# A change to a kernel

A Trainium2 kernel in raw Bass. Each change is traced through the code before it is run; then its result is given, and at the end why.

## The inputs

From the reference program:

~~~python
kernel_name = 'mk_lm_tower_d1_tok_ids1024_r4_0f86dd'
~~~

The reference program's inputs, by name, type and shape:

~~~text
x: int32 [2, 2048]
L0_tok_weight: float32 [256, 50257]
L0_tok_bias: float32 [256]
L0_attn_norm_g: float32 [256]
L0_attn_norm_b: float32 [256]
L0_attn_Wq: float32 [256, 1024]
L0_attn_Wkv: float32 [256, 2048]
L0_attn_q_scale: float32 [64]
L0_attn_k_scale: float32 [64]
L0_attn_null_kv: float32 [16, 4, 64]
L0_attn_Wout: float32 [1024, 256]
L0_ffn_gate_w: float32 [8, 256]
L0_ffn_lb_bias: float32 [8]
L0_ffn_w1: float32 [8, 256, 256]
L0_ffn_w2: float32 [8, 256, 256]
L0_ffn_cfc: float32 [256, 256]
L0_ffn_cproj: float32 [256, 256]
~~~

## The kernel

This version passes the check below. Parts that the changes do not touch are left out, as marked.

~~~python
import concourse.bass as bass
from concourse import mybir
from contextlib import ExitStack
def lm_tower_kernel(nc, x, table, tok_bias, norm_g, norm_b, Wq, Wkv, q_scale, k_scale, null_kv, Wout,
                    gate_w, lb_bias, w1, w2, cfc, cproj, out):
    fp32, fp16, bf16 = mybir.dt.float32, mybir.dt.float16, mybir.dt.bfloat16
    i32, u32 = mybir.dt.int32, mybir.dt.uint32
    ALU = mybir.AluOpType
    ACT = mybir.ActivationFunctionType
    AX = mybir.AxisListType
    NB, N = x.shape
    V, D = table.shape
    DH = q_scale.shape[0]
    H = Wq.shape[1] // DH
    NN = null_kv.shape[1] // 2
    E, HF = w1.shape[0], w1.shape[2]
    C = D // 128
    FC = HF // 128
    T = N // 128
    G = 4
    GW = G * 128
    NG = T // G
    NP = H // 2
    NK = N + NN
    TK = T + 1
    PG = T // 2 + 1
    EA = E + 1
    PAIRS = NB * NP
    start = 2.0 ** -0.5
    SLOPE = [start * start ** i for i in range(H)]
    QK_SCALE = 8.0
    LN_EPS = 1e-5
    NEG = -1e30
    ROWS = (64, 0)
    SPAN = (slice(0, 65), slice(0, 128))
    blocks = []
    for ig in range(NG):
        for jt in range(G * ig + G + 1):
            rows = 128 if jt < G * ig + G else NN
            blocks.append((ig, jt, rows, max(128 * (jt - G * ig) - NN, 0)))
# ... lines 41 to 46 stand in the diff
        widths = [512] * a + ([256, 258] if it % G == G - 1 else [128 * (it % G) + 128 + NN])
        k0 = 0
        for c, w in enumerate(widths):
            units.append((it, c, k0, w, c == len(widths) - 1))
            k0 += w
    UNITS = len(units)
# ... lines 53 to 67 stand in the diff
    def embed(b, t0, step):
# ... lines 69 to 81 stand in the diff
        for s in range(TK):
            s0 = t0 + step * s
            at(s0, "proj", t, s)
# ... lines 85 to 101 stand in the diff
            at(s0, "scores_a", t, n)
            at(s0 + 0.6, "max", t, n)
            if n in last_unit:
                ig = last_unit.index(n)
                at(s0 + 0.9, "shift", t, ig)
                at(s0 + 1.7, "turn_shift", t, ig)
                at(s0 + 2.3, "keep_shift", t, ig)
                at(s0 + 2.4, "put_shift", t, ig)
# ... lines 110 to 138 stand in the diff
                at(s + 3.5 + 0.8 * (u % 2), "store_y", b, u)
                at(s + 5.4 + 0.8 * (u % 2), "logits", b, u)
# ... lines 141 to 158 left out
    at(-46, "null_sum")
    at(-45, "null_root")
# ... lines 161 to 182 stand in the diff
    at(PAIR * (PAIRS - 1) + 1, "load_experts")
    gate(NB - 1, TAIL + 1, 4.5)
# ... lines 185 to 189 left out
    for _, _, kind, which in plan:
        if kind in SHARED:
# ... lines 192 to 195 left out
    with ctx:
        def sb(name, shape, dt=fp32):
            return ctx.enter_context(nc.sbuf_tensor(name, shape, dt))
        def sem(name):
            return ctx.enter_context(nc.semaphore(name))
        ident = sb("ident", [128, 128])
        ident16 = sb("ident16", [128, 128], fp16)
        mask_a = sb("mask_a", [128, 128 + NN], bf16)
        pos = sb("pos", [128, WR], fp16)
        tab_l = sb("tab_l", [128, 2, 512], bf16)
        tab_r = sb("tab_r", [128, 2, WR], bf16)
        key0 = sb("key0", [128, T, SLOTS])
        tab_k = sb("tab_k", [128, 2, T, SLOTS])
# ... lines 209 to 214 stand in the diff
        iota8 = sb("iota8", [128, E])
        bias_bc = sb("bias_bc", [128, D])
        g_col = sb("g_col", [128, C])
        b_col = sb("b_col", [128, C])
        scl = sb("scl", [128, DH])
# ... lines 220 to 225 left out
        xT = sb("xT", [128, C, NK])
        xnT = sb("xnT", [128, C, N])
        xs = sb("xs", [128, 4, D])
        xn = sb("xn", [128, 2, D])
        stats = sb("stats", [128, 4, 6])
        mv = sb("mv", [128, 3, NB, T, 2])
# ... lines 232 to 241 stand in the diff
        rnorm = sb("rnorm", [128, 2, 4])
        tqk = sb("tqk", [128, 2, 512])
        blk = sb("blk", [128, 2, 1152], fp16)
        STK, LOW, VT = 2 * NK, 2 * NK, TK * 2 * DH
        arena = [sb(f"arena{i}", [128, STK + LOW + VT]) for i in range(2)]
        stk = [a[:, 0:STK].bitcast(fp16).rearrange("p (z a n) -> p z a n", z=2, a=2) for a in arena]
        low = [a[:, STK:STK + LOW].bitcast(fp16).rearrange("p (z a n) -> p z a n", z=2, a=2) for a in arena]
        vt = [a[:, STK + LOW:].rearrange("p (t z d) -> p t z d", z=2, d=DH) for a in arena]
# ... lines 250 to 255 left out
        mk = sb("mk", [128, 2, G, SLOTS])
        rowmax = sb("rowmax", [128, 2, G])
# ... lines 258 to 269 stand in the diff
        GATE = EA * (C * HF + FC * D)
        lg, lgb, top, topi_, topf, oh0, oh1, sig = [
# ... lines 272 to 276 left out
        def bank(b):
            return ps[:, b, :]
        def bank16(b):
            return ps[:, b, :].bitcast(fp16)
        A0, S0, O0, M0 = 0, 2, 4, 6
        c_par = sem("c_par")
        e_par = sem("e_par")
        c_pool = sem("c_pool")
# ... lines 285 to 299 stand in the diff
        xt_out = sem("xt_out")
        wqkv_in = [sem(f"wqkv_in{i}") for i in range(2)]
        wo_in = [sem(f"wo_in{i}") for i in range(2)]
        nv_in = [sem(f"nv_in{i}") for i in range(2)]
        proj_done = sem("proj_done")
        sq_ready = sem("sq_ready")
        v_read = sem("v_read")
        p_read = sem("p_read")
# ... lines 308 to 320 stand in the diff
        ta_done = sem("ta_done")
        nk_in = sem("nk_in")
        low_in = [sem(f"low_in{i}") for i in range(PG)]
        tab_ready = sem("tab_ready")
        a_ready = sem("a_ready")
        a_read = sem("a_read")
        max_ready = sem("max_ready")
        aug_ready = sem("aug_ready")
        aug_tr = sem("aug_tr")
        aug_kept = sem("aug_kept")
# ... lines 331 to 333 left out
        exp_done = sem("exp_done")
# ... lines 335 to 341 stand in the diff
        yt_out = sem("yt_out")
# ... lines 343 to 348 left out
        h2_ready = sem("h2_ready")
# ... lines 350 to 356 stand in the diff
            if n > 0:
                eng.wait_ge(s, n)
        def shared_of(kind, *which):
            return bank(M0 + shared[(kind, which)][0] % 2)
# ... lines 361 to 364 left out
        def _(sp):
# ... lines 366 to 380 left out
            wo_v = Wout.rearrange("(n p) d -> n p d", p=128)
            def load_proj(t):
                p, r = t % NP, t % 2
                need(sp, proj_done, TK * (t - 1))
                sp.dma_start(wqkv[:, r, :, 0:128], wq_v[:, :, p, :]).then_inc(wqkv_in[r], 16)
                sp.dma_start(wqkv[:, r, :, 128:256], wkv_v[:, :, 0, p, :]).then_inc(wqkv_in[r], 16)
# ... lines 387 to 401 stand in the diff
                sp.dma_start(vt[r][0:NN, 0, :, :], nv[:, p, :, 1, :]).then_inc(nv_in[r], 16)
            def copy_low(t, g):
                r = t % 2
                sp.wait_ge(ta_done, PG * t + g + 1)
                if g == 0:
                    sp.wait_ge(nk_in, t + 1)
# ... lines 408 to 433 left out
            for _, _, kind, which in plan:
# ... lines 435 to 438 left out
                elif kind == "null_v":
                    null_v(*which)
                elif kind == "copy_low":
# ... lines 442 to 449 stand in the diff
                    store(*which)
            sp.wait_ge(stored, 16 * NB * NG)
        @block.gpsimd
        def _(pool):
            n = [0]
            def made(ins):
                n[0] += 1
                ins.then_inc(c_pool, 1)
                pool.wait_ge(c_pool, n[0])
            made(pool.memset(ident[:, :], 0.0))
# ... lines 460 to 466 stand in the diff
                pool.indirect_dma_start(h[:, b, u, :], None, table[:, :],
                                        bass.IndirectOffsetOnAxis(ap=idx[:, b, u:u + 1], axis=0),
                                        bounds_check=V - 1, oob_is_err=False).then_inc(gathered[b * T // 2 + u // 2], 16)
            def constants():
                made(pool.memset(mask_a[:, :], 0.0))
# ... lines 472 to 477 stand in the diff
                                        pattern=[[1, 128]], channel_multiplier=-1))
                ok = dict(allow_small_or_imprecise_dtypes=True)
                made(pool.iota(key_pos[:, :], pattern=[[128, TK]], base=-128 * (T - G), channel_multiplier=1, **ok))
# ... lines 481 to 493 left out
                pool.tensor_tensor(null_sq[:, :], null_k[:, :], null_k[:, :], ALU.mult).then_inc(null_sq_ready, 1)
            def null_root():
                pool.wait_ge(null_n_ready, 1)
                pool.tensor_scalar(null_n[:, :], null_n[:, :], 1e-24, None, ALU.max).then_inc(null_r_ready, 1)
                pool.wait_ge(null_r_ready, 1)
                pool.tensor_tensor(null_n[:, :], null_n[:, :], minus_half[0:H * NN, 0:1], ALU.pow).then_inc(null_r_ready, 1)
            def root(k, b, e):
# ... lines 501 to 507 stand in the diff
                n = TK * t + s
                rows, c0 = (128, 0) if s < T else (NN, 2)
                pool.wait_ge(ssq_ready, n + 1)
                pool.tensor_scalar(nsq[0:rows, s % 2, c0:4], ssq[0:rows, s % 2, c0:4], 1e-24, None, ALU.max).then_inc(nsq_ready, 1)
# ... lines 512 to 550 stand in the diff
                if kind == "constants":
# ... lines 552 to 558 left out
                elif kind in ("root1", "root2", "root3"):
# ... lines 560 to 569 stand in the diff
                act.wait_ge(null_turned, 1)
                nc.scalar.activation(null_ka[:, :], shared16_of("null_turn")[:, 0:H * NN], ACT.Copy).then_inc(null_ready, 1)
            def store_x(b, u):
# ... lines 573 to 578 stand in the diff
                                                bias=b_col[:, c:c + 1], scale=g_col[:, c:c + 1])
                last.then_inc(xt_out, 1)
            def square(t, s):
                n = TK * t + s
                rows, c0 = (128, 0) if s < T else (NN, 128)
                p = shared_of("proj", t, s)
                act.wait_ge(proj_done, n + 1)
                need(act, ssq_ready, n - 1)
# ... lines 587 to 596 stand in the diff
                                         tqk[:, g % 2, :].rearrange("p (z e d) -> p z e d", z=2, d=DH), ACT.Copy).then_inc(hi_ready, 1)
                else:
                    nc.scalar.activation(blk[0:NN, g % 2, 512:768].rearrange("p (e z d) -> p e z d", z=2, d=DH)[:, :, 1, :],
                                         tqk[0:NN, g % 2, 256:384].rearrange("p (e d) -> p e d", d=DH), ACT.Copy).then_inc(hi_ready, 1)
            def keep(t, g):
                r = t % 2
                src = shared16_of("turn", t, g)
# ... lines 604 to 608 left out
                else:
                    nc.scalar.activation(stk[r][:, 1, :, N:NK], src[:, 512:1024].rearrange("p (a n) -> p a n", a=2)[:, :, 0:NN],
                                         ACT.Copy).then_inc(ta_done, 1)
                if g == 0:
                    p = t % NP
                    act.wait_ge(ta_done, PG * t + 1)
# ... lines 615 to 623 stand in the diff
                if n >= PB:
                    on_dve, count = summed[n - PB]
# ... lines 626 to 644 stand in the diff
                                     shared_of("turn_y", b, u)[:, 0:C * 128].rearrange("p (c n) -> p c n", c=C),
                                     ACT.Copy).then_inc(yt_out, 1)
            def sigmoid(b):
                act.wait_ge(lg_ready, T * (b + 1))
                nc.scalar.activation(sig[:, :, :], lg[:, :, :], ACT.Exp, scale=-1.0).then_inc(ex_ready, 1)
# ... lines 650 to 655 left out
            for _, _, kind, which in plan:
# ... lines 657 to 660 left out
                elif kind == "high":
# ... lines 662 to 671 stand in the diff
                    store_y(*which)
# ... lines 673 to 679 left out
        def _(dve):
# ... lines 681 to 685 left out
            def link(ins):
                dve.wait_ge(chain, step(ins))
# ... lines 688 to 731 left out
            def ssq_(t, s):
                n = TK * t + s
                rows, c0 = (128, 0) if s < T else (NN, 2)
                dve.wait_ge(sq_ready, n + 1)
                need(dve, nsq_ready, n - 1)
                nc.vector.tensor_reduce(ssq[0:rows, s % 2, c0:4], sq[0:rows, s % 2, 64 * c0:256].rearrange("p (a d) -> p a d", d=DH),
# ... lines 738 to 752 stand in the diff
                    nc.vector.tensor_tensor(
                        blk[:, g % 2, DH:960].rearrange("p (z e d) -> p z e d", z=2, d=DH)[:, :, 0:7:2, :],
                        tqk[:, g % 2, :].rearrange("p (z e d) -> p z e d", z=2, d=DH),
                        blk[:, g % 2, :].rearrange("p (z e d) -> p z e d", z=2, d=DH)[:, :, 0:7:2, :],
                        ALU.subtract).then_inc(blk_ready, 1)
                else:
                    b2 = blk[0:NN, g % 2, 512:768].rearrange("p (e z d) -> p e z d", z=2, d=DH)
                    nc.vector.tensor_tensor(b2[:, :, 0, :], tqk[0:NN, g % 2, 256:384].rearrange("p (e d) -> p e d", d=DH),
                                            b2[:, :, 1, :], ALU.subtract).then_inc(blk_ready, 1)
# ... lines 762 to 769 stand in the diff
                    nc.vector.tensor_tensor_reduce(bank(A0 + hd)[:, 0:w], bank(A0 + hd)[:, 0:w], tab, 1.0, NEG, ALU.add, ALU.max,
                                                   mx[:, hd, it, c:c + 1]).then_inc(a_read, 1)
            def shift(t, ig):
                k = NG * t + ig
                its = slice(G * ig, G * ig + G)
                dve.wait_ge(a_read, 2 * (UNITS * t + last_unit[ig] + 1))
# ... lines 776 to 780 left out
                nc.vector.tensor_tensor(aug[:, k % 2, :, :], tab_g[:, :, its], rowmax[:, :, :], ALU.subtract).then_inc(aug_ready, 1)
            def keep_shift(t, ig):
# ... lines 783 to 785 left out
                    dve.wait_ge(aug_in[(k - 2) % NG], 32 * ((k - 2) // NG + 1))
# ... lines 787 to 822 stand in the diff
                dve.wait_ge(xt_ready, NB * T)
                need(dve, yt_ready, b * T + 2 * e - 2)
                for u in (2 * e, 2 * e + 1):
                    nc.vector.tensor_scalar(xs[:, u % 4, :], h[:, b, u, :], mv[:, 2, b, u, 0:1], rstd[:, 2, b, u:u + 1],
                                            ALU.subtract, ALU.mult).then_inc(y_ready, 1)
# ... lines 828 to 860 left out
            def add_y(b, m, k):
# ... lines 862 to 865 left out
                for s in range(2):
                    u = G * ig + 2 * k + s
                    last = nc.vector.scalar_tensor_tensor(out=h[:, b, u, :], in0=bank(A0 + n % 2)[:, s * D:s * D + D],
                                                          scalar=wmoe[:, b, u, e:e + 1], in1=h[:, b, u, :], op0=ALU.mult, op1=ALU.add)
                last.then_inc(h2_added, 1)
            for _, _, kind, which in plan:
# ... lines 872 to 877 left out
                elif kind == "add_o":
# ... lines 879 to 886 stand in the diff
                    unit(*which)
                elif kind == "low":
# ... lines 889 to 912 left out
        def _(pe):
            mm = nc.tensor.matmul
            tr = nc.tensor.transpose
            def shared_bank(kind, *which):
                k = shared[(kind, which)][0]
                if k >= 2:
                    before, count = shared_users[k - 2]
                    pe.wait_ge(RELEASE[before], count)
                return M0 + k % 2
# ... lines 922 to 963 left out
            def scores_a(t, n):
                it, c, k0, w, diag = units[n]
# ... lines 966 to 969 left out
                for i in range(2):
                    half = slice(DH * i, DH * i + DH)
                    mm(bank(A0 + i)[:, 0:w], l[half, 0, i, 128 * it:128 * it + 128], l[half, 1, i, k0:k0 + w],
                       start=True, stop=True).then_inc(a_ready, 1)
            def turn_shift(t, ig):
                k = NG * t + ig
                pe.wait_ge(aug_ready, k + 1)
# ... lines 977 to 983 stand in the diff
                    pe.wait_ge(aug_in[ig], 32 * (t + 1))
                    pe.wait_ge(ta_done, PG * t + min(2 * ig + 3, PG))
                    pe.wait_ge(nk_in, t + 1)
                    for g in range(min(2 * ig + 3, PG)):
                        pe.wait_ge(low_in[g], (64 if g < PG - 1 else 32) * (t + 1))
# ... lines 989 to 997 left out
                last = mm(dst[0:rows, 0:w], l[SPAN[hd], 1, hd, j], l[SPAN[hd], 0, hd, q], start=False, stop=not diag)
                if diag:
                    mw = min(128 - m0, w)
# ... lines 1001 to 1030 stand in the diff
                for c in range(C):
                    last = tr(bank(k)[:, c * 128:c * 128 + 128], xs[:, u % 4, c * 128:c * 128 + 128], ident[:, :])
                last.then_inc(yt_ready, 1)
            def logits(b, u):
                pe.wait_ge(yt_out, T * b + u + 1)
                k = shared_bank("logits", b, u)
                for c in range(C):
                    last = mm(bank(k)[:, 0:E], yT[b][:, c, 128 * u:128 * u + 128], gw[:, c, :], start=(c == 0), stop=(c == C - 1))
                last.then_inc(gate_ready, 1)
            def first(b, m):
                n = EA * NG * b + m
                e, ig = divmod(m, NG)
# ... lines 1043 to 1049 stand in the diff
                for f in range(FC):
                    for c in range(C):
                        last = mm(bank(S0 + 2 * (n % 2) + f), w1s[:, e, c, f * 128:f * 128 + 128], yT[b][:, c, ig * GW:ig * GW + GW],
                                  start=(c == 0), stop=(c == C - 1))
                last.then_inc(h1_ready, 1)
# ... lines 1055 to 1119 left out
~~~

## The check

Each version is built for the chip and then run in the instruction-level simulator with its race detector on. The run must end, and the outputs must be finite and agree with the reference within bounds. A version can fail by a data race, a semaphore race, a deadlock, NaN or inf, wrong values, a read of memory that it has not written, or a refusal by the build. The simulator fills memory that was never written with NaN and refuses most reads of bytes that still belong to an earlier tile.

## Change 1, to the kernel above

~~~diff
--- before.py
+++ after.py
@@ -41,6 +41,8 @@
     BLKS = len(blocks)
     PAIR = 2 * BLKS
     last_block = [max(m for m in range(BLKS) if blocks[m][0] == ig) for ig in range(NG)]
+    def block_of(m):
+        return (m % 2, *blocks[m // 2])
     units = []
     for it in range(T):
         a = it // G
@@ -53,15 +55,20 @@
     SLOTS = NG + 1
     last_unit = [max(n for n in range(UNITS) if units[n][0] // G == ig) for ig in range(NG)]
     WR = 512 + NN
-    def side(m):
-        return m % 2 if blocks[m % BLKS][0] else 0
     PB = 6
-    DVE_SUMS = ()
+    AB = 3
+    DVE_SUMS = ((NG - 1, 1),)
     summed, so_far = [], [0, 0]
     for n in range(PAIRS * PAIR):
-        on_dve = blocks[n % BLKS][0] in DVE_SUMS
-        so_far[on_dve] += 1
+        hd, ig, jt, _, _ = block_of(n % PAIR)
+        on_dve = (ig, hd) in DVE_SUMS
+        adds = jt > 0 or ig == 0
+        so_far[on_dve] += adds
         summed.append((on_dve, so_far[on_dve]))
+    for n in range(PAIRS * PAIR):
+        hd, ig, jt, _, _ = block_of(n % PAIR)
+        if jt == 0 and ig > 0:
+            summed[n] = summed[n + 2]
     plan = []
     def at(time, kind, *which):
         plan.append((round(time, 4), len(plan), kind, which))
@@ -69,13 +76,13 @@
         for e in range(T // 2):
             s = t0 + step * e
             at(s, "embed", b, e)
-            at(s + 1.0, "root1", b, e)
-            at(s + 2.0, "norm1", b, e)
-            at(s + 3.4, "root2", b, e)
-            at(s + 4.4, "norm2", b, e)
+            at(s + 0.6, "root1", b, e)
+            at(s + 1.8, "norm1", b, e)
+            at(s + 2.4, "root2", b, e)
+            at(s + 3.6, "norm2", b, e)
             for u in (2 * e, 2 * e + 1):
-                at(s + 5.4 + 0.8 * (u % 2), "turn_x", b, u)
-                at(s + 5.9 + 0.8 * (u % 2), "store_x", b, u)
+                at(s + 4.6 + 0.8 * (u % 2), "turn_x", b, u)
+                at(s + 5.1 + 0.8 * (u % 2), "store_x", b, u)
     def project(t, t0, step):
         at(t0 - 60, "load_proj", t)
         at(t0 + 40, "load_out", t)
@@ -85,17 +92,16 @@
             at(s0 + 0.5, "square", t, s)
             at(s0 + 1.2, "ssq", t, s)
             at(s0 + 1.3, "inv_norm", t, s)
-            at(s0 + 2.9, "unit", t, s)
-            at(s0 + 3.0, "scale_k", t, s)
+            at(s0 + 2.6, "unit", t, s)
             if s == 0:
-                at(s0 + 3.1, "null_v", t)
+                at(s0 + 2.7, "null_v", t)
             if s % 2 == 1 or s == T:
                 g = s // 2
-                at(s0 + 4.2, "high", t, g)
-                at(s0 + 5.0, "low", t, g)
-                at(s0 + 6.0, "turn", t, g)
-                at(s0 + 6.5, "keep", t, g)
-                at(s0 + 6.6, "copy_low", t, g)
+                at(s0 + 3.5, "high", t, g)
+                at(s0 + 4.3, "low", t, g)
+                at(s0 + 5.3, "turn", t, g)
+                at(s0 + 5.8, "keep", t, g)
+                at(s0 + 5.9, "copy_low", t, g)
     def maxima(t, t0, step):
         for n in range(UNITS):
             s0 = t0 + step * n
@@ -110,29 +116,24 @@
     wout_from = [-1000.0]
     def attend(t, t0):
         for m in range(PAIR):
-            s0 = t0 + m - 0.9 * (m % 2)
-            at(s0, "scores", t, m)
-            at(s0 + 0.5, "exp", t, m)
-            at(s0 + 1.4, "sum_p", t, m)
+            at(t0 + m - 0.9 * (m % 2), "scores", t, m)
+            at(t0 + m - 0.9 * (m % 2) + 0.5, "exp", t, m)
+            at(t0 + m - 0.9 * (m % 2) + 1.4, "sum_p", t, m)
             at(t0 + (m | 1) + 1.9, "values", t, m)
-        for hd in range(2):
-            for ig in range(NG):
-                e0 = t0 + ((hd * BLKS + last_block[ig]) | 1)
-                at(e0 + 2.4, "keep_o", t, hd, ig)
-                at(e0 + 2.6, "sums", t, hd, ig)
-                at(e0 + 3.1, "keep_l", t, hd, ig)
-                at(e0 + 3.2, "turn_l", t, hd, ig)
-                at(e0 + 6.0, "inv_l", t, hd, ig)
-                for k in range(G):
-                    w0 = max(e0 + 6.3, wout_from[0] + 2)
-                    wout_from[0] = w0
-                    at(w0, "wout", t, hd, ig, k)
-                    at(w0 + 0.6, "add_o", t, hd, ig, k)
+        for ig in range(NG):
+            e0 = t0 + 2 * last_block[ig] + 1
+            at(e0 + 2.6, "sums", t, ig)
+            at(e0 + 3.2, "divide", t, ig)
+            for k in range(G):
+                w0 = max(e0 + 5.3, wout_from[0] + 2)
+                wout_from[0] = w0
+                at(w0, "wout", t, ig, k)
+                at(w0 + 0.6, "add_o", t, ig, k)
     def gate(b, t0, step):
         for e in range(T // 2):
             s = t0 + step * e
             at(s, "norm3", b, e)
-            at(s + 1.0, "root3", b, e)
+            at(s + 0.8, "root3", b, e)
             at(s + 2.0, "norm_y", b, e)
             for u in (2 * e, 2 * e + 1):
                 at(s + 3.0 + 0.8 * (u % 2), "turn_y", b, u)
@@ -161,22 +162,18 @@
     at(-44, "null_unit")
     at(-43, "null_turn")
     at(-42, "null_keep")
-    at(-30, "tables", 0)
-    project(0, -44, 1.6)
-    maxima(0, -17, 0.9)
+    project(0, -45, 1.6)
+    maxima(0, -20, 0.9)
     for t in range(1, PAIRS):
-        project(t, PAIR * (t - 1) + 1.6, 3.2)
-        at(PAIR * t - 66.5 if t > 1 else 27, "tables", t)
-        if t > 1:
-            maxima(t, PAIR * t - 59.5, 1.85)
-        else:
-            maxima(t, 32, 1.75)
+        project(t, PAIR * t - 70, 5.0)
+        maxima(t, PAIR * t - 34, 1.85)
     for t in range(PAIRS):
+        at(PAIR * t - 38 if t else -25, "tables", t)
         attend(t, PAIR * t)
     for b in range(1, NB):
         for u in range(T):
             at(PAIR * (b * NP - 4) + BLKS + 3 + 2.4 * u, "gather", b, u)
-        embed(b, PAIR * (b * NP - 2) + 50, 3.8)
+        embed(b, PAIR * (b * NP - 1) - 62, 10)
     for b in range(NB - 1):
         gate(b, PAIR * (PAIRS - 1) + 2, 4.5)
     TAIL = PAIR * PAIRS + 14
@@ -209,6 +206,7 @@
         tab_g = sb("tab_g", [128, 2, T])
         mask_b = sb("mask_b", [128, 128], bf16)
         slopes = sb("slopes", [128, H])
+        back = sb("back", [128, H])
         key_pos = sb("key_pos", [128, TK])
         btab = sb("btab", [128, H, TK])
         group_pos = sb("group_pos", [128, T])
@@ -232,10 +230,8 @@
         var = sb("var", [128, 3, NB, T])
         rstd = sb("rstd", [128, 3, NB, T])
         minus_half = sb("minus_half", [128, 4])
-        eps = sb("eps", [128, 2])
         wqkv = sb("wqkv", [128, 2, C, 3 * 128])
-        wo = sb("wo", [128, 2, 2, D])
-        raw = sb("raw", [128, 2, 256])
+        wo = sb("wo", [128, 2, D])
         sq = sb("sq", [128, 2, 256])
         ssq = sb("ssq", [128, 2, 4])
         nsq = sb("nsq", [128, 2, 4])
@@ -258,12 +254,10 @@
         aug = sb("aug", [128, 2, 2, G], fp16)
         augs = sb("augs", [2 * G, 2, 128], fp16)
         probs = sb("probs", [128, PB, GW])
-        acc = sb("acc", [128, 2, GW])
-        ones = sb("ones", [128, 32])
+        acc = sb("acc", [128, AB, GW])
+        ones = sb("ones", [128, DH])
         otf = sb("otf", [128, 2, GW])
-        l_row = low[1][96:97, 0, 0, 0:4 * GW].bitcast(fp32).rearrange("o (z n) -> o z n", z=2)
-        l_col = sb("l_col", [128, 2, G])
-        rl = sb("rl", [128, 2, G])
+        rl = sb("rl", [128, GW])
         null_k, null_sq = [arena[1][0:H * NN, DH * i:DH * i + DH] for i in range(2)]
         k_scl = arena[1][:, 4 * DH:5 * DH]
         null_blk = arena[1][0:H * NN, 2 * DH:3 * DH].bitcast(fp16).rearrange("p (a d) -> p a d", a=2)
@@ -285,15 +279,15 @@
         c_dve = sem("c_dve")
         null_sq_ready = sem("null_sq_ready")
         null_n_ready = sem("null_n_ready")
-        null_r_ready = sem("null_r_ready")
         null_u_ready = sem("null_u_ready")
         null_turned = sem("null_turned")
+        nsq_ready = sem("nsq_ready")
+        var_eps = [sem(f"var_eps{i}") for i in range(3)]
         null_ready = sem("null_ready")
         chain = sem("chain")
         idx_in = sem("idx_in")
         gathered = [sem(f"gathered{i}") for i in range(NB * T // 2)]
         var_ready = [sem(f"var_ready{i}") for i in range(3)]
-        var_eps = [sem(f"var_eps{i}") for i in range(3)]
         rstd_ready = [sem(f"rstd_ready{i}") for i in range(3)]
         x_ready = sem("x_ready")
         xt_ready = sem("xt_ready")
@@ -308,13 +302,11 @@
         sum_dve = sem("sum_dve")
         sum_pool = sem("sum_pool")
         l_ready = sem("l_ready")
-        l_read = sem("l_read")
-        l_in = [sem(f"l_in{i}") for i in range(2)]
+        rl_ready = sem("rl_ready")
         ssq_ready = sem("ssq_ready")
-        nsq_ready = sem("nsq_ready")
         rnorm_ready = sem("rnorm_ready")
         qk_read = sem("qk_read")
-        scaled = sem("scaled")
+        null_r_ready = sem("null_r_ready")
         hi_ready = sem("hi_ready")
         blk_ready = sem("blk_ready")
         tr_done = sem("tr_done")
@@ -335,7 +327,6 @@
         pv_done = sem("pv_done")
         o_read = sem("o_read")
         w_ready = sem("w_ready")
-        rl_ready = sem("rl_ready")
         w_added = sem("w_added")
         y_ready = sem("y_ready")
         yt_ready = sem("yt_ready")
@@ -350,7 +341,7 @@
         h2_added = sem("h2_added")
         stored = sem("stored")
         NPAR = 8
-        RELEASE = {"proj": p_read, "sums": l_read, "turn_shift": aug_kept, "wout": w_added, "turn": ta_done,
+        RELEASE = {"proj": p_read, "sums": rl_ready, "turn_shift": aug_kept, "wout": w_added, "turn": ta_done,
                    "turn_x": xt_out, "turn_y": yt_out, "logits": lg_ready, "null_turn": null_ready}
         POOL_FIRST, POOL_ALL = [0], [0]
         def need(eng, s, n):
@@ -387,15 +378,8 @@
                 sp.dma_start(wqkv[:, r, :, 256:384], wkv_v[:, :, 1, p, :]).then_inc(wqkv_in[r], 16)
             def load_out(t):
                 p, r = t % NP, t % 2
-                need(sp, w_ready, 2 * T * (t - 1))
-                for hd in range(2):
-                    for half in (slice(0, DH), slice(DH, 128)):
-                        sp.dma_start(wo[half, r, hd, :], wo_v[p, DH * hd:DH * hd + DH, :]).then_inc(wo_in[r], 16)
-            def turn_l(t, hd, ig):
-                o = (2 * t + hd) * NG + ig
-                sp.wait_ge(l_read, o + 1)
-                need(sp, rl_ready, o - 1)
-                sp.dma_start(l_col[:, o % 2, :], l_row[:, o % 2, :]).then_inc(l_in[o % 2], 16)
+                need(sp, w_ready, T * (t - 1))
+                sp.dma_start(wo[:, r, :], wo_v[p, :, :]).then_inc(wo_in[r], 16)
             def null_v(t):
                 p, r = t % NP, t % 2
                 sp.wait_ge(v_read, TK * t + 1)
@@ -442,8 +426,6 @@
                     copy_low(*which)
                 elif kind == "put_shift":
                     put_shift(*which)
-                elif kind == "turn_l":
-                    turn_l(*which)
                 elif kind == "load_experts":
                     load_experts()
                 elif kind == "store":
@@ -460,7 +442,6 @@
             made(pool.affine_select(out=ident[:, :], in_=ident[:, :], compare_op=ALU.not_equal, fill=1.0, base=0,
                                     pattern=[[-1, 128]], channel_multiplier=1))
             made(pool.memset(minus_half[:, :], -0.5))
-            made(pool.memset(eps[:, :], LN_EPS))
             made(pool.tensor_copy(ident16[:, :], ident[:, :]))
             POOL_FIRST[0] = n[0]
             def gather(b, u):
@@ -472,6 +453,7 @@
                 made(pool.memset(mask_b[:, :], 0.0))
                 for i in range(H):
                     made(pool.memset(slopes[:, i:i + 1], SLOPE[i]))
+                    made(pool.memset(back[:, i:i + 1], -SLOPE[i] * WR))
                 made(pool.affine_select(out=mask_a[:, :], in_=mask_a[:, :], compare_op=ALU.is_ge, fill=NEG, base=NN,
                                         pattern=[[-1, 128 + NN]], channel_multiplier=1))
                 made(pool.affine_select(out=mask_b[:, :], in_=mask_b[:, :], compare_op=ALU.is_ge, fill=NEG, base=0,
@@ -501,7 +483,7 @@
                 n = b * T // 2 + e + 1
                 us = slice(2 * e, 2 * e + 2)
                 pool.wait_ge(var_ready[k], n)
-                pool.tensor_tensor(var[:, k, b, us], mv[:, k, b, us, 1], eps[:, :], ALU.add).then_inc(var_eps[k], 1)
+                pool.tensor_scalar(var[:, k, b, us], mv[:, k, b, us, 1], LN_EPS, None, ALU.add).then_inc(var_eps[k], 1)
                 pool.wait_ge(var_eps[k], n)
                 pool.tensor_tensor(rstd[:, k, b, us], var[:, k, b, us], minus_half[:, 0:2], ALU.pow).then_inc(rstd_ready[k], 1)
             def inv_norm(t, s):
@@ -512,39 +494,24 @@
                 pool.wait_ge(nsq_ready, n + 1)
                 need(pool, qk_read, n - 1)
                 pool.tensor_tensor(rnorm[0:rows, s % 2, c0:4], nsq[0:rows, s % 2, c0:4], minus_half[0:rows, c0:4], ALU.pow).then_inc(rnorm_ready, 1)
-            def scale_k(t, s):
-                g, rows = s // 2, 128 if s < T else NN
-                k = tqk[0:rows, g % 2, 256 + 128 * (s % 2):384 + 128 * (s % 2)]
-                pool.wait_ge(qk_read, TK * t + s + 1)
-                k = k.rearrange("p (a d) -> p a d", a=2)
-                pool.tensor_tensor(k, k, scl[0:rows, :].unsqueeze(1).to_broadcast([rows, 2, DH]), ALU.mult).then_inc(scaled, 1)
-            def tables(t):
-                need(pool, a_read, 2 * UNITS * t)
-                need(pool, aug_ready, NG * t)
-                for hd in range(2):
-                    slope = slopes[:, 2 * (t % NP) + hd:2 * (t % NP) + hd + 1]
-                    pool.tensor_scalar(tab_l[:, hd, :], pos[:, 0:512], slope, None, ALU.mult).then_inc(tab_ready, 1)
-                    pool.tensor_scalar(tab_r[:, hd, :], pos[:, :], -float(WR), slope, ALU.add, ALU.mult).then_inc(tab_ready, 1)
-                    pool.tensor_scalar(tab_k[:, hd, :, :], key0[:, :, :], slope, None, ALU.mult).then_inc(tab_ready, 1)
-                    pool.tensor_scalar(tab_g[:, hd, :], group_pos[:, :], slope, None, ALU.mult).then_inc(tab_ready, 1)
-                pool.wait_ge(tab_ready, 10 * t + 8)
-                for hd in range(2):
-                    pool.tensor_tensor(tab_r[:, hd, WR - 128 - NN:], tab_r[:, hd, WR - 128 - NN:], mask_a[:, :], ALU.add).then_inc(tab_ready, 1)
             def sum_p(t, m):
                 n = PAIR * t + m
-                ig, jt, rows, c0 = blocks[m % BLKS]
-                o = (2 * t + m // BLKS) * NG + ig
+                hd, ig, jt, rows, c0 = block_of(m)
                 on_dve, count = summed[n]
-                if on_dve:
+                if on_dve or (ig > 0 and jt == 0):
                     return
-                a = acc[0:rows, o % 2, c0:GW]
+                i = 2 * (NG * t + ig) + hd
+                a = acc[0:rows, i % AB, c0:GW]
+                p = probs[0:rows, n % PB, 0:GW - c0]
                 pool.wait_ge(exp_done, n + 1)
                 need(pool, sum_pool, count - 1)
-                if jt == 0:
-                    need(pool, l_ready, o - 1)
-                    pool.tensor_copy(a, probs[0:rows, n % PB, 0:GW - c0]).then_inc(sum_pool, 1)
+                if jt == (1 if ig else 0):
+                    need(pool, l_ready, (i - AB) // 2 + 1)
+                if ig == 0 and jt == 0:
+                    pool.tensor_copy(a, p).then_inc(sum_pool, 1)
                 else:
-                    pool.tensor_tensor(a, a, probs[0:rows, n % PB, 0:GW - c0], ALU.add).then_inc(sum_pool, 1)
+                    first = ig > 0 and jt == 1
+                    pool.tensor_tensor(a, probs[0:rows, (n - 2) % PB, 0:GW] if first else a, p, ALU.add).then_inc(sum_pool, 1)
             for _, _, kind, which in plan:
                 if kind == "sum_p":
                     sum_p(*which)
@@ -560,10 +527,6 @@
                     root(int(kind[4]) - 1, *which)
                 elif kind == "inv_norm":
                     inv_norm(*which)
-                elif kind == "scale_k":
-                    scale_k(*which)
-                elif kind == "tables":
-                    tables(*which)
         @block.scalar
         def _(act):
             def null_keep():
@@ -573,6 +536,7 @@
                 src = shared_of("turn_x", b, u)
                 act.wait_ge(xt_ready, T * b + u + 1)
                 act.wait_ge(c_par, 16 * NPAR)
+                need(act, proj_done, TK * (NP * b - 1) + u + 2)
                 nc.scalar.activation(xT[:, :, NN + 128 * u:NN + 128 * u + 128], src[:, 0:C * 128].rearrange("p (c n) -> p c n", c=C), ACT.Copy)
                 for c in range(C):
                     last = nc.scalar.activation(xnT[:, c, 128 * u:128 * u + 128], src[:, (C + c) * 128:(C + c + 1) * 128], ACT.Identity,
@@ -587,10 +551,11 @@
                 nc.scalar.activation(sq[0:rows, s % 2, c0:256], p[0:rows, c0:256], ACT.Square).then_inc(sq_ready, 1)
                 need(act, pv_done, PAIR * (t - 1))
                 nc.scalar.activation(vt[t % 2][0:rows, s, :, :], p[0:rows, 256:384].rearrange("p (a d) -> p a d", a=2), ACT.Copy).then_inc(v_read, 1)
-                need(act, qk_read, n - 1)
-                nc.scalar.activation(raw[0:rows, s % 2, c0:256], p[0:rows, c0:256], ACT.Copy).then_inc(p_read, 1)
+                need(act, blk_ready, PG * t + s // 2 - 1)
+                nc.scalar.activation(tqk[0:rows, s // 2 % 2, :].rearrange("p (z u n) -> p z u n", z=2, u=2)[:, c0 // 128:2, s % 2, :],
+                                     p[0:rows, c0:256].rearrange("p (z n) -> p z n", n=128), ACT.Copy).then_inc(p_read, 1)
             def high(t, g):
-                act.wait_ge(scaled, TK * t + min(2 * g + 2, TK))
+                act.wait_ge(qk_read, TK * t + min(2 * g + 2, TK))
                 need(act, tr_done, PG * t + g - 1)
                 if g < PG - 1:
                     nc.scalar.activation(blk[:, g % 2, :].rearrange("p (z e d) -> p z e d", z=2, d=DH)[:, :, 0:7:2, :],
@@ -615,9 +580,9 @@
                     nc.scalar.activation(stk[r][:, 1, :, 0:NN], null_ka[:, 2 * NN * p:2 * NN * (p + 1)].rearrange("p (a n) -> p a n", a=2),
                                          ACT.Copy).then_inc(nk_in, 1)
             def exp(t, m):
-                ig, jt, rows, c0 = blocks[m % BLKS]
+                hd, ig, jt, rows, c0 = block_of(m)
                 n, w = PAIR * t + m, GW - c0
-                hh = 2 * (t % NP) + m // BLKS
+                hh = 2 * (t % NP) + hd
                 z = jt - G * ig + T - G
                 act.wait_ge(s_ready, n + 1)
                 need(act, pv_done, n - PB + 1)
@@ -626,19 +591,18 @@
                     act.wait_ge(sum_dve if on_dve else sum_pool, count)
                 nc.scalar.activation(probs[0:rows, n % PB, 0:w], bank(S0 + n % 2)[0:rows, 0:w], ACT.Exp,
                                      bias=btab[0:rows, hh, z:z + 1]).then_inc(exp_done, 1)
-            def keep_o(t, hd, ig):
-                o = (2 * t + hd) * NG + ig
-                act.wait_ge(pv_done, PAIR * t + BLKS * hd + last_block[ig] + 1)
-                need(act, w_ready, G * (o - 1))
-                rows = 128 if ig else DH
-                nc.scalar.activation(otf[0:rows, o % 2, :], bank(O0 + o % 2)[0:rows, :], ACT.Copy).then_inc(o_read, 1)
-            def keep_l(t, hd, ig):
-                o = (2 * t + hd) * NG + ig
-                act.wait_ge(l_ready, o + 1)
-                if o >= 2:
-                    act.wait_ge(l_in[o % 2], 16 * (o // 2))
-                nc.scalar.activation(l_row[:, o % 2, :].rearrange("o (p k) -> o k p", k=G),
-                                     shared_of("sums", t, hd, ig)[0:1, :].rearrange("o (k p) -> o k p", k=G), ACT.Copy).then_inc(l_read, 1)
+            def tables(t):
+                if t == 0:
+                    act.wait_ge(c_pool, POOL_ALL[0])
+                need(act, a_read, 2 * UNITS * t)
+                need(act, aug_ready, NG * t)
+                for hd in range(2):
+                    hh = 2 * (t % NP) + hd
+                    slope = slopes[:, hh:hh + 1]
+                    nc.scalar.activation(tab_l[:, hd, :], pos[:, 0:512], ACT.Copy, scale=slope).then_inc(tab_ready, 1)
+                    nc.scalar.activation(tab_r[:, hd, :], pos[:, :], ACT.Identity, bias=back[:, hh:hh + 1], scale=slope).then_inc(tab_ready, 1)
+                    nc.scalar.activation(tab_k[:, hd, :, :], key0[:, :, :], ACT.Copy, scale=slope).then_inc(tab_ready, 1)
+                    nc.scalar.activation(tab_g[:, hd, :], group_pos[:, :], ACT.Copy, scale=slope).then_inc(tab_ready, 1)
             def store_y(b, u):
                 act.wait_ge(yt_ready, T * b + u + 1)
                 nc.scalar.activation(yT[b][:, :, 128 * u:128 * u + 128],
@@ -662,10 +626,8 @@
                     high(*which)
                 elif kind == "keep":
                     keep(*which)
-                elif kind == "keep_o":
-                    keep_o(*which)
-                elif kind == "keep_l":
-                    keep_l(*which)
+                elif kind == "tables":
+                    tables(*which)
                 elif kind == "store_x":
                     store_x(*which)
                 elif kind == "store_y":
@@ -738,15 +700,17 @@
                                         AX.X, ALU.add).then_inc(ssq_ready, 1)
             def unit(t, s):
                 n, g = TK * t + s, s // 2
-                rows, z0 = (128, 0) if s < T else (NN, 1)
+                rows = 128 if s < T else NN
                 dve.wait_ge(rnorm_ready, n + 1)
                 dve.wait_ge(p_read, n + 1)
-                need(dve, blk_ready, PG * t + g - 1)
-                nc.vector.tensor_tensor(
-                    tqk[0:rows, g % 2, :].rearrange("p (z u a d) -> p z u a d", z=2, u=2, a=2)[:, z0:2, s % 2, :, :],
-                    raw[0:rows, s % 2, 128 * z0:256].rearrange("p (z a d) -> p z a d", a=2, d=DH),
-                    rnorm[0:rows, s % 2, 2 * z0:4].rearrange("p (z a) -> p z a", a=2).unsqueeze(3).to_broadcast([rows, 2 - z0, 2, DH]),
-                    ALU.mult).then_inc(qk_read, 1)
+                q, k = [tqk[0:rows, g % 2, 256 * z + 128 * (s % 2):256 * z + 128 * (s % 2) + 128].rearrange("p (a d) -> p a d", d=DH)
+                        for z in range(2)]
+                if s < T:
+                    nc.vector.tensor_tensor(q, q, rnorm[0:rows, s % 2, 0:2].unsqueeze(2).to_broadcast([rows, 2, DH]), ALU.mult)
+                for hd in range(2):
+                    last = nc.vector.scalar_tensor_tensor(out=k[:, hd, :], in0=k[:, hd, :], scalar=rnorm[0:rows, s % 2, 2 + hd:3 + hd],
+                                                          in1=scl[0:rows, :], op0=ALU.mult, op1=ALU.mult)
+                last.then_inc(qk_read, 1)
             def low_(t, g):
                 dve.wait_ge(hi_ready, PG * t + g + 1)
                 if g < PG - 1:
@@ -762,8 +726,10 @@
             def max_(t, n):
                 it, c, k0, w, diag = units[n]
                 if n == 0:
-                    dve.wait_ge(tab_ready, 10 * (t + 1))
+                    dve.wait_ge(tab_ready, 8 * (t + 1))
                     need(dve, mk_ready, NG * t)
+                    for hd in range(2):
+                        link(nc.vector.tensor_tensor(tab_r[:, hd, WR - 128 - NN:], tab_r[:, hd, WR - 128 - NN:], mask_a[:, :], ALU.add))
                 for hd in range(2):
                     tab = tab_r[:, hd, WR - w:] if diag else tab_l[:, hd, 0:w]
                     dve.wait_ge(a_ready, 2 * (UNITS * t + n) + hd + 1)
@@ -787,36 +753,39 @@
                 nc.vector.tensor_copy(augs[:, k % 2, :], shared16_of("turn_shift", t, ig)[0:2 * G, 0:128]).then_inc(aug_kept, 1)
             def sum_p(t, m):
                 n = PAIR * t + m
-                ig, jt, rows, c0 = blocks[m % BLKS]
-                o = (2 * t + m // BLKS) * NG + ig
+                hd, ig, jt, rows, c0 = block_of(m)
                 on_dve, count = summed[n]
-                if not on_dve:
+                if not on_dve or (ig > 0 and jt == 0):
                     return
-                a = acc[0:rows, o % 2, c0:GW]
+                i = 2 * (NG * t + ig) + hd
+                a = acc[0:rows, i % AB, c0:GW]
+                p = probs[0:rows, n % PB, 0:GW - c0]
                 dve.wait_ge(exp_done, n + 1)
                 need(dve, sum_dve, count - 1)
-                if jt == 0:
-                    need(dve, l_ready, o - 1)
-                    nc.vector.tensor_copy(a, probs[0:rows, n % PB, 0:GW - c0]).then_inc(sum_dve, 1)
+                if jt == (1 if ig else 0):
+                    need(dve, l_ready, (i - AB) // 2 + 1)
+                if ig == 0 and jt == 0:
+                    nc.vector.tensor_copy(a, p).then_inc(sum_dve, 1)
                 else:
-                    nc.vector.tensor_tensor(a, a, probs[0:rows, n % PB, 0:GW - c0], ALU.add).then_inc(sum_dve, 1)
-            def inv_l(t, hd, ig):
-                o = (2 * t + hd) * NG + ig
-                dve.wait_ge(l_in[o % 2], 16 * (o // 2 + 1))
-                need(dve, w_added, G * (o - 1))
-                nc.vector.reciprocal(rl[:, o % 2, :], l_col[:, o % 2, :]).then_inc(rl_ready, 1)
-            def add_o(t, hd, ig, k):
-                o = (2 * t + hd) * NG + ig
-                n = o * G + k
+                    first = ig > 0 and jt == 1
+                    nc.vector.tensor_tensor(a, probs[0:rows, (n - 2) % PB, 0:GW] if first else a, p, ALU.add).then_inc(sum_dve, 1)
+            def divide(t, ig):
+                o = NG * t + ig
+                dve.wait_ge(l_ready, o + 1)
+                nc.vector.reciprocal(rl[:, :], shared_of("sums", t, ig)[:, :]).then_inc(rl_ready, 1)
+                dve.wait_ge(rl_ready, o + 1)
+                dve.wait_ge(pv_done, PAIR * t + 2 * last_block[ig] + 2)
+                need(dve, w_ready, G * (o - 1))
+                nc.vector.tensor_tensor(otf[:, o % 2, :], bank(O0 + o % 2), rl[:, :], ALU.mult).then_inc(o_read, 1)
+            def add_o(t, ig, k):
+                n = (NG * t + ig) * G + k
                 it, b = G * ig + k, t // NP
-                src = shared_of("wout", t, hd, ig, k)
+                src = shared_of("wout", t, ig, k)
                 dve.wait_ge(w_ready, n + 1)
-                dve.wait_ge(rl_ready, o + 1)
                 need(dve, w_added, n - T + 1)
-                nc.vector.scalar_tensor_tensor(out=h[:, b, it, :], in0=src[:, 0:D], scalar=rl[:, o % 2, k:k + 1],
-                                               in1=h[:, b, it, :], op0=ALU.mult, op1=ALU.add).then_inc(w_added, 1)
+                nc.vector.tensor_tensor(h[:, b, it, :], src[:, 0:D], h[:, b, it, :], ALU.add).then_inc(w_added, 1)
             def norm3(b, e):
-                need(dve, w_added, (b + 1) * NP * 2 * T)
+                need(dve, w_added, (b + 1) * NP * T)
                 stats_of(2, b, e, [h[:, b, 2 * e + u, :] for u in range(2)])
             def norm_y(b, e):
                 dve.wait_ge(rstd_ready[2], b * T // 2 + e + 1)
@@ -879,8 +848,8 @@
                     add_o(*which)
                 elif kind == "sum_p":
                     sum_p(*which)
-                elif kind == "inv_l":
-                    inv_l(*which)
+                elif kind == "divide":
+                    divide(*which)
                 elif kind == "ssq":
                     ssq_(*which)
                 elif kind == "unit":
@@ -977,7 +946,7 @@
                 z = shared_bank("turn_shift", t, ig)
                 tr(bank16(z)[0:2 * G, 0:128], aug[:, k % 2, :, :].rearrange("p a u -> p (a u)"), ident16[:, :]).then_inc(aug_tr, 1)
             def scores(t, m):
-                hd, (ig, jt, rows, c0) = m // BLKS, blocks[m % BLKS]
+                hd, ig, jt, rows, c0 = block_of(m)
                 n, w = PAIR * t + m, GW - c0
                 s, l = stk[t % 2], low[t % 2]
                 if jt == 0:
@@ -1001,30 +970,32 @@
                     last = mm(dst[0:rows, 0:mw], ident16[0:rows, 0:rows], mask_b[0:rows, m0:m0 + mw], start=False, stop=True)
                 last.then_inc(s_ready, 1)
             def values(t, m):
-                hd, (ig, jt, rows, c0) = m // BLKS, blocks[m % BLKS]
-                n, o = PAIR * t + m, (2 * t + m // BLKS) * NG + ig
+                hd, ig, jt, rows, c0 = block_of(m)
+                n, o = PAIR * t + m, NG * t + ig
                 if jt == 0:
                     pe.wait_ge(nv_in[t % 2], 16 * (t // 2 + 1))
                     pe.wait_ge(v_read, TK * t + min(G * ig + G + 1, TK))
                     need(pe, o_read, o - 1)
                 pe.wait_ge(exp_done, n + 1)
-                z = side(m)
-                mm(bank(O0 + o % 2)[DH * z:DH * z + DH, c0:GW], vt[t % 2][0:rows, jt, hd, :], probs[0:rows, n % PB, 0:GW - c0],
-                   start=(jt <= (1 if ig else 0)), stop=(jt >= G * ig + G - (1 if ig else 0))).then_inc(pv_done, 1)
-            def sums(t, hd, ig):
-                on_dve, count = summed[PAIR * t + BLKS * hd + last_block[ig]]
-                pe.wait_ge(sum_dve if on_dve else sum_pool, count)
-                z = shared_bank("sums", t, hd, ig)
-                mm(bank(z)[0:32, :], ones[:, :], acc[:, ((2 * t + hd) * NG + ig) % 2, :], start=True, stop=True).then_inc(l_ready, 1)
-            def wout(t, hd, ig, k):
-                o, r = (2 * t + hd) * NG + ig, t % 2
+                mm(bank(O0 + o % 2)[DH * hd:DH * hd + DH, c0:GW], vt[t % 2][0:rows, jt, hd, :], probs[0:rows, n % PB, 0:GW - c0],
+                   start=(jt == 0), stop=(jt == G * ig + G)).then_inc(pv_done, 1)
+            def sums(t, ig):
+                m = 2 * last_block[ig]
+                for n in (PAIR * t + m, PAIR * t + m + 1):
+                    on_dve, count = summed[n]
+                    pe.wait_ge(sum_dve if on_dve else sum_pool, count)
+                z = shared_bank("sums", t, ig)
+                for hd in range(2):
+                    last = mm(bank(z)[DH * hd:DH * hd + DH, :], ones[:, :], acc[:, (2 * (NG * t + ig) + hd) % AB, :], start=True, stop=True)
+                last.then_inc(l_ready, 1)
+            def wout(t, ig, k):
+                o, r = NG * t + ig, t % 2
                 if k == 0:
                     pe.wait_ge(o_read, o + 1)
-                    if hd == 0 and ig == 0:
-                        pe.wait_ge(wo_in[r], 64 * (t // 2 + 1))
-                z = shared_bank("wout", t, hd, ig, k)
-                rows = 128 if ig else DH
-                mm(bank(z)[:, 0:D], otf[0:rows, o % 2, 128 * k:128 * k + 128], wo[0:rows, r, hd, :], start=True, stop=True).then_inc(w_ready, 1)
+                    if ig == 0:
+                        pe.wait_ge(wo_in[r], 16 * (t // 2 + 1))
+                z = shared_bank("wout", t, ig, k)
+                mm(bank(z)[:, 0:D], otf[:, o % 2, 128 * k:128 * k + 128], wo[:, r, :], start=True, stop=True).then_inc(w_ready, 1)
             def turn_y(b, u):
                 pe.wait_ge(y_ready, T * b + u + 1)
                 k = shared_bank("turn_y", b, u)
@@ -1043,7 +1014,7 @@
                 if n == 0:
                     pe.wait_ge(e_par, 64)
                     pe.wait_ge(exp_done, PAIR * PAIRS)
-                    pe.wait_ge(o_read, 2 * NG * PAIRS)
+                    pe.wait_ge(o_read, NG * PAIRS)
                 if m == 0:
                     pe.wait_ge(yt_out, T * (b + 1))
                 need(pe, hid_ready, n - 1)
~~~

### Trace

1. The diff, hunk by hunk.
 - `block_of` interleaves the two heads; `side` goes; `AB = 3`; `DVE_SUMS = ((NG - 1, 1),)`; `summed` is rebuilt.
 - Plan times move for embed, project, attend, gate, tables and maxima.
 - Buffers: `back`, `acc` with 3 slots, `ones` at 64 columns and `rl` at [128, GW] come in; `eps`, `raw`, `l_row` and `l_col` go; `wo` is halved.
 - Semaphores: `l_read`, `l_in` and `scaled` go; `RELEASE["sums"]` becomes `rl_ready`.
 - SP: `load_out` is one DMA; `turn_l` goes.
 - Pool: `scale_k` and `tables` go; `root` uses an immediate; `sum_p` skips the first block.
 - ACT: `square` writes `tqk`; `store_x` gains a wait; `tables` arrives; `keep_o` and `keep_l` go.
 - DVE: `unit` works in place, `max_` adds the mask, `divide` is new, `add_o` is a plain add.
 - PE: `scores`, `values`, `sums` and `wout` are re-indexed, and the `o_read` total before the experts changes.

2. Sizes. The old `l_row` takes `4 * GW` = 2048 columns of an axis `NK` long, and the widths give NN = 2. N = 2048 fits: T = 16, NG = 4, PG = 9, TK = 17, BLKS = 5+9+13+17 = 44, PAIR = 88. The plan numbers below use these.

3. `summed`. For ig = 0 every block adds. For ig = 1, m = 10 and 11 (jt 0) skip, and `summed[n] = summed[n + 2]` gives them the count of the jt 1 add. That add reads `probs[0:rows, (n - 2) % PB, 0:GW]`; n-2 is the same head's jt 0, with c0 = 0 and 128 rows. Can exp overwrite it early? Exp n+4 reuses that slot and waits for `summed[n-2]`, now the jt 1 add itself. `exp_done >= n+1` covers both reads. Closed.

4. `acc` slots. i = 2*(NG*t+ig)+hd, slot i % 3. The former user i-3 was read by the sums of o = (i-3)//2, and the wait is `(i - AB) // 2 + 1`: i = 3 waits 1, i = 4 waits 1, i = 9 waits 4. The counts match, and `sums` waited for both heads' counters, so the earlier writer on Pool or DVE is ordered too. Rows and columns are all written at first use, since c0 = 0 there.
 Does this wait lock? In a later pair, hd 1 of ig 0 waits on Pool at 88t+1.5 for the sums planned at 88(t-1)+87+2.6 = 88t+1.6. Those sums need adds earlier in the queues, and the PE work between does not need a later Pool item. No cycle.

5. `values`. Heads write partitions 0–63 and 64–127 of bank O0+o%2. Each opens with jt 0, c0 = 0. Do two open groups clear each other? The Trainium skill's PSUM page says the clear covers only the 32-partition quadrants written, and groups in different quadrants are independent. Bank reuse waits `o_read >= o-1`, which is the divide of o-2.

6. `divide`. `l_ready >= o+1`, reciprocal of the shared bank into `rl`, then a wait on `rl_ready` closes the read on the same engine. `pv_done >= PAIR*t + 2*last_block+2` covers both heads (o = 0: 10). `w_ready >= G*(o-1)` frees otf slot o%2. Could the reciprocal overwrite `rl` before the former multiply has read it? PE ran `wout` of o-1, which waits `o_read >= o`, before the sums of o (14.3 against 29.6), so `l_ready` carries that order. The multiply has one PSUM input. Release of the sums bank by `rl_ready` is correct, as the reciprocal is its only reader.

7. `wout` and `add_o`. `wo[:, r, :]` holds 128 rows, two heads of 64, matching the otf rows. One DMA gives 16, and the wait is 16*(t//2+1). `load_out` waits T*(t-1), all uses of t-2. n = T*t + it, so `w_added >= n-T+1` is the former add on that row. `norm3` waits (b+1)*NP*T, the new total. The last add falls near 88*PAIRS+10.9, before TAIL. The expert start waits NG*PAIRS, equal to the count of divides.

8. `square` into `tqk`. Indices: z selects 256, u selects 128; s = 16 writes z = 1 and u = 0, columns 256–383, as `low_` reads. The guard is `blk_ready >= PG*t + s//2 - 1`. PG is 9, so slot g % 2 does not follow the global index: t, g = 0 uses slot 0 like t-1, g = 8, but the wait 9t-1 covers only g = 7. Formerly DVE wrote here, behind its own `low_`; now ACT does.
 Is `low_(t-1, 8)` unordered with this write? On PE, `turn(t-1, 8)` at 88t-72.7 precedes `proj(t, 0)` at 88t-70. The transpose consumes `blk` from `low_`, and the square waits for `proj_done`. ACT also runs `keep(t-1, 8)` first. The wait inside `turn` is on a line left out, but a transpose of `blk` cannot be right without it. For t = 1 the gap is wider (-13 against 18). `high` runs on ACT itself, which alone orders nothing, but `low_` waits for its `hi_ready`, so the chain holds it too. Ordered by the chain, not by the printed guard.

9. `unit`. It waits `rnorm_ready` and `p_read`, scales q and each k head in place, and the last instruction carries `qk_read`. The three write disjoint columns, and `high` waits `qk_read`. `scl` was read on Pool; who wrote it is left out, but any order Pool had precedes `rnorm_ready`, which DVE waits on. Product order changes only rounding.

10. `store_x`. Columns 2+128u to 129+128u touch tiles u and u+1; the need TK*(NP*b-1)+u+2 covers proj s = u+1. The plan puts u = 15 at 13.9 after that pair's time base, and proj s = 16 at 10. No lock.

11. `tables` on ACT. `c_pool` is awaited at t = 0, and `back` is written by `made` in `constants`. Identity with bias -slope*WR equals (pos-WR)*slope. Eight increments; DVE waits 8*(t+1) and adds the mask with `link`, so the reduce sees it. Overwrite waits on `a_read` and `aug_ready` cover all of t-1. At 88t-38 it follows the last maximum and shift of t-1 near 88t-41. A [128,1] scale on ACT is legal by the skill's ScalarE page.

12. Plan of scores. For ig = 3, m = 54: the last unit's shift is kept near 88t+48 and copy_low g = 8 is at 88t+15.9, both earlier. For ig = 2, m = 28 against 16.5. `project(0)` moves one earlier and the embed chain about 0.8; the first embed's start is left out. That margin cannot be checked.

13. Space: `raw` and half of `wo` free 4 KiB, while `acc` and `rl` take 4 KiB; `ones` and `back` add under 200 bytes. Small growth.

14. No fault follows from the printed lines. The riskiest new access is ACT's write of `tqk` at t's first tile, closed by the PE order of `turn` before `proj` with `act.wait_ge(proj_done, n + 1)`. Residual doubt sits in the left-out first embed and `scl` lines. The forecast is a pass.

Verdict before the run: it passes the check (chance of passing: 77 in 100).

### Result

The version passed the check.

## Why change 1 passed

A near version failed with a data race:

~~~text
RaceCondition: Single-core race (core 0)
WRITE(xT) without proper synchronization with prior op READ(xT) which is PE instruction #4051, but this WRITE is only synchronized with PE instructions through #4048.
Prior Instruction I-33602 :  PE Matmult out=[dt.float32@ps_set+3712:[[4096, 128], [1, 256]]] in=[dt.float32@wqkv_set+896:[[1536, 128], [1, 256]], dt.float32@xT_set+1536:[[4100, 128], [1, 128]]] start_tensor_calc=True stop_tensor_calc=False tile_size=(128, 128) tile_position=(0, 0) 
[cut]
~~~

From that version to this one:

~~~diff
--- before.py
+++ after.py
@@ -174,5 +174,5 @@
         for u in range(T):
             at(PAIR * (b * NP - 4) + BLKS + 3 + 2.4 * u, "gather", b, u)
-        embed(b, PAIR * (b * NP - 2) + 50, 3.8)
+        embed(b, PAIR * (b * NP - 1) - 62, 10)
     for b in range(NB - 1):
         gate(b, PAIR * (PAIRS - 1) + 2, 4.5)
@@ -537,4 +537,5 @@
                 act.wait_ge(xt_ready, T * b + u + 1)
                 act.wait_ge(c_par, 16 * NPAR)
+                need(act, proj_done, TK * (NP * b - 1) + u + 2)
                 nc.scalar.activation(xT[:, :, NN + 128 * u:NN + 128 * u + 128], src[:, 0:C * 128].rearrange("p (c n) -> p c n", c=C), ACT.Copy)
                 for c in range(C):
~~~

`xT` has one buffer for all sequences. `store_x(b, u)` writes columns 2+128u to 129+128u, touching tiles u and u+1, which the last pair of sequence b-1 still reads in its `proj`. The rule comes from the code and the message: the write needs a wait covering those reads.

In the passing kernel before the change, that pair's last projection was planned at 52.8 past `PAIR * (b * NP - 2)`, its `square` at 53.3 and the first `store_x` at 55.9. ACT's `act.wait_ge(proj_done, n + 1)` in that `square` covered every read.

Change 1 moves projection s to 18+5s. The near version kept `embed(b, PAIR * (b * NP - 2) + 50, 3.8)`. Its `store_x` u = 12 falls at 77.9, after its `turn_x` (77.4) but before `square` s = 12 (78.5), and writes 1538 to 1665. The message's read starts at `xT_set+1536`, tile 12. The write is not named; u = 12 is likely, because its `turn_x` is the last printed PE work planned before projection 12 (78), which fits #4048 just ahead of #4051. The write of u = 11 (74.9) also comes before `square` s = 12, but several scores and values are planned on PE between its `turn_x` (74.4) and projection 12.

Here `need(act, proj_done, TK * (NP * b - 1) + u + 2)` covers s = u+1 exactly. The later embed, step 10, puts u = 15 at 101.9, after projection 16 at 98. With the old timing, u = 15 at 82.5 would wait for projection 16 ahead of squares that release its bank: likely a deadlock, not run.

On a chip. No chip run of this version is shown, and a pass in the simulator leaves that open.

The trace in hindsight. The forecast was right. Step 10 decided it: its tiles, count and the times 13.9 and 10 recount correctly, and it closes the `xT` risk, though step 14 ranked `tqk` as riskier.

Step 8 is false in "(-13 against 18)": `turn(0, 8)` is planned at -45+25.6+5.3 = -14.1; the order stands. Step 9 is also off in "Product order changes only rounding": the key was multiplied by `rnorm` and then by `scl` before the change, and `scalar_tensor_tensor` keeps that order.

Step 8 also leaned on the left-out wait in `turn`, step 9 on the unseen writer of `scl`, and step 12 on the unseen first embed. The pass settles these doubts for the simulator only.

To carry over. When a change retimes the readers of a single-buffered tile, check whether the next writer's order rested on an earlier wait in its own queue that the new times move behind it. Count the replacement wait against every tile the write straddles.
